# A change to a kernel

A Trainium2 kernel in raw Bass. Each change is traced through the code before it is run; then its result is given, and at the end why.

## The inputs

From the reference program:

~~~python
kernel_name = 'mk_gnn_preln_d2_gnn_r8_d3d61d'
~~~

The reference program's inputs, by name, type and shape:

~~~text
x: float32 [1250, 1024]
src: int32 [20000]
dst: int32 [20000]
edge_weight: float32 [20000]
L0_gnn_wenc: float32 [500, 1024]
L0_gnn_benc: float32 [500]
L0_gnn_wdec: float32 [1024, 500]
L0_gnn_bdec: float32 [1024]
L0_gnn_conv_weight: float32 [500, 500]
L0_gnn_lin_weight: float32 [500, 500]
L1_gnn_W: float32 [1024, 1024]
L1_gnn_b: float32 [1024]
~~~

## The kernel

This version passes the check below. Parts that the changes do not touch are left out, as marked.

~~~python
from contextlib import ExitStack
import concourse.bass as bass
from concourse import mybir
ALU = mybir.AluOpType
ACT = mybir.ActivationFunctionType
AX = mybir.AxisListType.X
F32 = mybir.dt.float32
F32R = mybir.dt.float32r
F16 = mybir.dt.float16
BF16 = mybir.dt.bfloat16
I32 = mybir.dt.int32
U32 = mybir.dt.uint32
NODES, D, F, EDGES = 1250, 1024, 500, 20000
P = 128
T = 10
KD = D // P
KF = 4
FP = KF * P
B = 2 * P
NB = 5
S = 500
NS = 3
W = 25
NW = NODES // W
WS = S // W
WC = W * T
SUB = 5
SD = W // SUB
KC = SD * T
ROWS = NODES // SD
EP = 125
RG = ROWS // EP
ALIGN = 16
ROW = 128
HC = EDGES // ALIGN // EP
CH = EDGES // EP
RING = 3
UNITS = 4
STG = 4
PIECE = 5
XBANKS = 6
LATE = 2
XRING = 6
WPARTS = 3
LAG = 2
SIGS = 4
FIRST = 6
AHEAD = 2
OPEN = 4.0
PAIR = 2
IDLE = (20, 4, 4, 4, 2)
EARLY = [(0, 0, k) for k in range(3)] + [(1, 0, k) for k in range(3)] + [(0, 1, 0), (0, 1, 1), (0, 0, 3), (0, 1, 2), (0, 1, 3)]
EARLY += [(0, 0, 4), (0, 1, 4), (0, 0, 5), (0, 1, 5), (0, 0, 6), (0, 1, 6), (1, 0, 3), (0, 0, 7), (0, 1, 7), (1, 0, 4), (1, 0, 5), (1, 0, 6), (1, 0, 7)]
HSCALE = 1024.0
BY_DMA = 3
XSCALE = 1024.0
MAGIC = 12582912.0
EPS = 1e-5
KEY, SLO, W1, W2, W3 = range(5)
NODESP = P * T
HK = KD // 2
LEFTS = 4
ZCOLS = 2 * P * NB
PRODUCTS = (
    ((0, 1), 0, (0, 0)),
    ((0, 0), 1, (0, 0)),
    ((0, 0), 1, (1, 0)),
    ((1, 0), 1, (1, 1)),
    ((0, 1), 1, (0, 1)),
    ((0, 0), 2, (1, 1)),
    ((1, 1), 2, (1, 0)),
)
NP = len(PRODUCTS)
HALVED = [("o", NP - 2, NB - 1), ("o", NP - 1, NB - 1)]
FINAL = {out: p for p, (_, _, out) in enumerate(PRODUCTS)}
CHAIN = {p: max([q for q in range(p) if PRODUCTS[q][1] == PRODUCTS[p][1]], default=None) for p in range(NP)}
LEFT_SUMS = {2: ((0, 0), (1, 0), (0, 0)), 4: ((0, 1), (0, 1), (0, 0)), 5: ((0, 0), (1, 1), (0, 0))}
RIGHTS = (
    (3, (0, 1), (0, 0)),
    (2, (1, 1), "before"),
    (6, (1, 0), "before"),
    (5, (1, 1), (0, 1)),
    (4, (1, 1), None),
    (0, (1, 0), None),
    (1, (0, 0), None),
)
NK = len(RIGHTS) - 2
RIGHT_AT = ((1, 2), (1, 13), (13, 14), (24, 24), (None, 25), (None, 34), (None, 36))
TRADES = ((0, 2), (1, None), (2, 3), (None, 4), (3, None), (4, 5), (None, 6))
def tile_rows(t):
    return min(P, NODES - P * t)
def feat_rows(f):
    return min(P, F - P * f)
def block_cols(b):
    return min(B, NODES - B * b)
def agg_cols(n):
    return min(S, NODES - S * n)
def by_dma(s):
    return s[0] == "t" and s[1] >= BY_DMA
def schedule():
    def turn(b):
        return [("t", b, q) for q in range(KD // 2)]
    def statistics(b):
        return [("stats", 2 * b), ("stats", 2 * b + 1), ("var", 2 * b, 2 * b + 2), ("scale", 2 * b, 2 * b + 2)]
    def norms(b):
        return [("norm", 2 * b), ("norm", 2 * b + 1)]
    def encoder(b):
        return [("e", b, f) for f in range(KF)]
    def lo(*groups):
        return [("lo", *g) for g in groups]
    def mix(*lists):
        return [s for _, _, s in sorted(((j + 0.5) / len(l), i, s) for i, l in enumerate(lists) for j, s in enumerate(l))]
    cut_we = [("cut", "we", k) for k in range(KD)]
    cut_wc = [("cut", "wc", k) for k in range(KF)]
    cut_wl = [("cut", "wl", k) for k in range(KF)]
    opening = [("swl", 0, f) for f in range(KF)]
    t0, t1, e = turn(0), turn(1), encoder(0)
    first, second, third = statistics(0), statistics(1), statistics(2)
    steps = [("idents",)] + first[:3] + [("stats0", 2)] + first[3:] + [("starts",), second[0], norms(0)[0], second[1], norms(0)[1], second[2], ("pads",)]
    steps += cut_we[:3] + t0[:2] + lo(t0[0]) + [t0[2]] + lo(t0[1]) + [t0[3]] + lo(t0[2], t0[3]) + cut_we[3:]
    steps += [second[3]] + norms(1)
    steps += [third[0], e[0], e[1], t1[0], ("parts",)] + lo(e[0]) + [third[1], t1[1], third[2]] + t1[2:] + norms(2)[:1] + lo(t1[0])
    steps += [third[3]] + lo(e[1], t1[1], t1[2], t1[3]) + [e[2], ("fields",)] + lo(e[2]) + [e[3]] + norms(2)[1:]
    dense = []
    def both(block):
        return [p for g in block for p in (g, ("lo", *g))]
# ... lines 127 to 138 left out
    def due(w):
        return w + OPEN * (NW - w) / NW
    stream = [(0, ("hot", 0)), (0, ("hot", 1))]
    for w in range(NW):
        stream += [(due(w), ("win", w))]
        j = w - WS - STG
        if j >= 0 and j % 3 == 0 and j // 3 < WS // PIECE:
            stream += [(due(w), ("piece", j // 3))]
        if w + 2 < NW:
# ... lines 148 to 150 left out
    for i, s in enumerate(dense + [("end",)]):
        while stream and i >= begin and (stream[0][0] * total <= spent * NW or s[0] == "end"):
            if stream[0][1] == ("hot", 0):
                steps += [("lo", *g) for g in late]
                late = []
            steps += [stream.pop(0)[1]]
            if len(late) > LAG:
                steps += [("lo", *late.pop(0))]
        if s[0] != "end":
            steps += [s]
            if i >= begin:
                spent += s[0] in ("e", "g", "swl")
        if s[0] in ("e", "g", "t", "edges") and not by_dma(s):
            late += [s]
        if len(late) > LAG:
            steps += [("lo", *late.pop(0))]
    steps += [("lo", *g) for g in late]
    steps += [("general",)]
    sums = list(range(T))
    for n in range(NS):
        if n:
            steps += [("swl", n, f) for f in range(KF)]
        units = [("unit", n, k) for k in range(T)]
        steps += units[:AHEAD] + (opening[2:] if n == 0 else [])
        for k in range(T):
            steps += units[k + AHEAD:k + AHEAD + 1]
            steps += [("sk", n, k)]
            if n == 0:
                steps += [("degree", k)] + ([("flip", k)] if k < T - 2 else [])
            if (n, k) == (1, 0):
                steps += [("degrees",), ("row",), ("flip", T - 2), ("flip", T - 1)]
            if n == 1 and k > 2:
                steps += [("rowsum", sums.pop(0)) for _ in range(1 if k in (4, 6) else 2) if sums]
            if n == NS - 1 and k % 2 and k > 1:
                steps += [("cut", "wd", k // 2 - 1)]
        if n + 1 < NS:
            steps += [("raw", n + 1)] + ([("load", "wd")] if n == 1 else [])
        steps += [("s", n)]
    for t in range(T):
        steps += [("p", t), ("stats1", t), ("roots1", t), ("norm1", t)]
        if t:
            steps += [("h1lo", t - 1)]
    steps += [("h1lo", T - 1), ("load", "w1")]
    steps += [("layer1",), ("bias",)]
    shares = [("share", t) for t in range(T)]
    products = [(p, b) for p in range(NP) for b in range(NB)]
    for b in range(NB):
        for f in range(KD):
            steps += [("z", b, f)]
            if b < 3 and f % 2:
                steps += shares[:1]
                shares = shares[1:]
            here = KD * b + f
            for i, (_, _, minus) in enumerate(RIGHTS):
                if minus and RIGHT_AT[i][0] == here:
                    steps += [("mix", i, k) for k in range(HK)]
            for i in range(len(RIGHTS)):
                if RIGHT_AT[i][1] == here:
                    steps += [("right", i, k) for k in range(HK)]
        steps += [("fold", b)]
        if b >= NB - LEFTS + 1:
            steps += [("left", *products[b - NB + LEFTS - 1])]
    steps += [("trade",)]
    for i, (p, b) in enumerate(products):
        steps += [("sum", *s) for s in products[i + LEFTS:i + LEFTS + 1] if s[0] in LEFT_SUMS]
        steps += [("left", *s) for s in products[i + LEFTS - 1:i + LEFTS]]
        steps += [("o", p, b)]
        if b == NB - 1 and p + 2 < NP:
            steps += [("fetch", p + 2)]
    return steps
def build(nc, x, edge_rows, heads_dst, nat_src, nat_dst, nat_w,
          wenc, benc, wdec, wconv, wlin, w1, b1, out):
    adj = nc.dram_tensor("adj_scratch", (P, NW, WC), F32).ap()
    rest = nc.dram_tensor("rest_scratch", (P, T, NODES), F16).ap()
    row = nc.dram_tensor("row_scratch", (T, P), F32).ap()
    kept = nc.dram_tensor("right_scratch", (NK, P, 2, HK, D // 2), F32).ap()
    STEPS = schedule()
    banks_of, before_in_bank, accs, frees, his, last, turns = {}, {}, {}, {}, {}, {}, {}
    def bank_for(g, first, n):
        i = turns.get((first, n), 0)
        turns[first, n] = i + 1
        banks_of[g] = first + i % n
        before_in_bank[g] = last.get(banks_of[g])
        last[banks_of[g]] = g
    dense = (0, XBANKS)
    for s in STEPS:
        if s[0] == "p":
            if dense != (0, 8):
                turns[0, 8] = XBANKS
            dense = (0, 8)
        if s[0] == "swl":
            bank_for(("s", s[1], s[2]), *dense)
# ... lines 243 to 264 left out
        elif s[0] == "lo":
            frees[s[1:]] = len(frees)
    nth = {(p, b): p * NB + b for p in range(NP) for b in range(NB)}
    sums = {s: i + 1 for i, s in enumerate([s for s in STEPS if s[0] in ("fold", "sum")])}
    mixes = {s[1:]: i + 1 for i, s in enumerate([s for s in STEPS if s[0] == "mix"])}
    made = {p: i for i, (p, _, _) in enumerate(RIGHTS)}
    cuts = {s: i for i, s in enumerate([s for s in STEPS if s[0] == "cut"])}
    with ExitStack() as ctx:
        base = (nc.sbuf_base + 31) // 32 * 32
        def at(name, shape, dt, off):
            n = 1
            for s in shape[1:]:
                n *= s
            assert base + off + n * (2 if dt in (F16, BF16) else 4) <= nc.sbuf_usable_end, name
            return nc.alloc_sbuf_tensor_at(name, shape, dt, offset=base + off)
        def sem(name):
            return ctx.enter_context(nc.semaphore(name))
        top = [0]
        def small(name, shape, dt):
            n = 1
            for s in shape[1:]:
                n *= s
            off = top[0]
            top[0] += (n * (2 if dt in (F16, BF16) else 4) + 31) // 32 * 32
            return at(name, shape, dt, off)
# ... lines 290 to 316 left out
        csum = small("csum", [P, T], F32)
        cb = small("cb", [P, T], F32)
        minus_half = small("minus_half", [P, 2], F32)
        epsc = small("epsc", [P, 1], F32)
# ... lines 321 to 326 left out
        R_HT = (top[0] + 31) // 32 * 32
        R_C = R_HT + 40000
        R_H0T = R_HT + 4 * KD * ZCOLS + 4 * 8192 + 1024
        R_STG = R_H0T + 32768
        R_RAW = R_STG + 4000 + SIGS * B * 4
        R_G = R_RAW + 20000
        R_OX = R_G + 40960
        R_X = R_OX + (RING * SUB * (256 + 8 * KC) + 31) // 32 * 32
        R_END = R_X + 4 * 4096
        assert R_C + 32768 <= R_H0T and base + R_END <= nc.sbuf_usable_end, (base + R_END, nc.sbuf_usable_end)
        hT = [at(f"hT{i}", [P, KF, NODES], F32R, R_HT + 20000 * i) for i in range(2)]
        cnt = at("cnt", [P, T, NODESP], F16, R_C)
        h0T = [[at(f"h0T{b}{i}", [P, KD, B], F32R, R_H0T + 16384 * b + 8192 * i) for i in range(2)] for b in range(2)]
        stage = at("stage", [P, STG, WC], F32, R_STG)
        sig = at("sig", [P, SIGS, B], F32, R_STG + 4000)
        o_src = at("o_src", [128, RING, SUB, 128], BF16, R_OX)
        o_key = at("o_key", [128, RING, SUB, 1 + WPARTS, KC], BF16, R_OX + RING * SUB * 256)
        we = [at(f"we{i}", [P, KD, F], F32R, R_G + 16000 * i) for i in range(2)]
        h0 = [at(f"h0_{i}", [P, D], F32, R_X + 4096 * i if i < 4 else R_G + 32768 + 4096 * (i - 4)) for i in range(XRING)]
        edges = at("edges", [EP, RG, 3, ROW], I32, R_RAW)
        er = [at(f"er{i}", [EP, RG, ROW], F32, R_RAW + 3072 + 1024 * i) for i in range(5)]
        fld = at("fld", [EP, 5, RG, ROW], BF16, R_RAW + 3072 + 1024 * 5)
        heads_i = at("heads_i", [EP, HC], I32, R_RAW + 10752)
        heads = at("heads", [EP, HC], F32, R_RAW + 10880)
        firsts = at("firsts", [EP, ROWS], F16, R_RAW + 11008)
        x16 = [at(f"x16_{i}", [P, 2, D], F16, R_RAW + 11776 + 4096 * i) for i in range(2)]
        h16T = at("h16T", [P, 2, KD, B], F16, R_RAW)
        before = at("before", [EP, HC, ROWS], F16, R_C)
        wc = [at(f"wc{i}", [P, KF, F], F32R, R_X + 8000 * i) for i in range(2)]
        g_ = [at(f"g{i}", [P, T, F], F32R, R_G + 20000 * i) for i in range(2)]
        wl = [at(f"wl{i}", [P, KF, F], F32R, R_H0T + 8000 * i) for i in range(2)]
        units = [at(f"unit{i}", [P, UNITS, S], F32R, R_H0T + 16384 + 8000 * i) for i in range(2)]
        gen_i = [at(f"gen_i{i}", [EP, CH], I32, R_H0T + 16384 + 640 * i) for i in range(2)]
        gen = [at(f"gen{i}", [EP, CH], F32, R_H0T + 16384 + 640 * (2 + i)) for i in range(13)]
        gen16 = at("gen16", [EP, CH], BF16, R_H0T + 16384 + 640 * 15)
        gen_src = [at(f"gen_src{i}", [EP, 128], BF16, R_OX + 256 * i) for i in range(1 + WPARTS)]
        gen_key = at("gen_key", [EP, WC], BF16, R_OX + 1024)
        rest16 = [at(f"rest16_{i}", [P, WC], F16, R_STG + 2016 + 512 * i) for i in range(2)]
        weighted = at("weighted", [P, NODES], F16, R_STG)
        raw = at("raw", [P, WS, T, W], F32, R_RAW)
        a2 = at("a2", [P, T, NODESP], F16, R_OX)
        st = hT
        wd = [at("wd_hi", [P, KF, D], F32R, R_C + 16384), at("wd_lo", [P, KF, D], F32R, R_C)]
        x1_at = [4096 * i for i in range(4)] + [R_RAW - R_H0T + 3616 + 4096 * i for i in range(4)] + [R_RAW - R_H0T - 480, 16384]
        x1 = [at(f"x1_{t}", [P, D], F32, R_H0T + o) for t, o in enumerate(x1_at)]
        relu1 = at("relu1", [P, 2, D], F32, R_H0T + 20480)
        b1_bc = at("b1_bc", [P, D], F32, R_H0T + 29696)
        bt = at("bt", [P, D], F32, R_H0T + 33792)
        assert R_H0T + 58368 <= R_G
        h1 = [at("h1_hi", [P, T, D], F16, R_G), at("h1_lo", [P, T, D], F16, R_G + 20480)]
        zs = at("zs", [P, KD, ZCOLS], F32, R_HT)
        right_at = R_HT + 4 * KD * ZCOLS
        both = [at(f"right{i}", [P, 2, HK, D // 2], F32R, right_at + 16384 * i) for i in range(2)]
        right = [[both[i][:, j, :, :] for j in range(2)] for i in range(2)]
        second, whole = [[at(f"{n}{i}", [P, HK, D // 2], F32, right_at + 16384 * i + 8192 * j) for i in range(2)]
                        for j, n in enumerate(("second", "whole"))]
        left_at = R_H0T + 20480
        left = [at(f"left{j}", [P, LEFTS, HK, P], F32R, left_at + 2048 * LEFTS * j) for j in range(2)]
        assert right_at + 32768 <= R_H0T and left_at + 4096 * LEFTS <= R_RAW - 480
        cut_of = {
            "we": (at("we_raw", [P, KD, F], F32, R_G + 16000), we),
            "wc": (at("wc_raw", [P, KF, F], F32, R_X + 8000), wc),
            "wl": (at("wl_raw", [P, KF, F], F32, R_H0T + 8000), wl),
            "wd": (at("wd_raw", [P, KF, D], F32, R_C), wd),
        }
        bank = [ctx.enter_context(nc.psum_tensor(f"bank{i}", [128, 512], F32)) for i in range(8)]
        wbank = bank[XBANKS:]
        heads_in = sem("heads_in")
        heads_ready = sem("heads_ready")
        before_ready = sem("before_ready")
        rows_in = sem("rows_in")
        benc_in = sem("benc_in")
        b1_in = sem("b1_in")
        x_in = [sem(f"x_in{t}") for t in range(T)]
        cut_in = {n: sem(f"{n}_in") for n in ("wc", "wl", "wd")}
        we_in = [sem(f"we_in{i}") for i in range(2)]
        w1_in = [sem(f"w1_in{i}") for i in range(len(RIGHTS))]
        kept_out = [sem(f"kept_out{i}") for i in range(NK)]
        kept_in = {p: sem(f"kept_in{p}") for p in range(2, NP)}
        zs_ready = sem("zs_ready")
        pad_ready = sem("pad_ready")
        summed = sem("summed")
        left_hi = sem("left_hi")
        left_ready = sem("left_ready")
        mixed = sem("mixed")
        right_hi = sem("right_hi")
# ... lines 413 to 461 left out
        h1_hi_ready = sem("h1_hi_ready")
        h1_ready = sem("h1_ready")
        cb_ready = sem("cb_ready")
        bt_ready = sem("bt_ready")
        xo_ready = sem("xo_ready")
        row_out = sem("row_out")
        row_in = sem("row_in")
# ... lines 469 to 483 left out
        def acc_done(eng, g):
            eng.wait_ge(acc_ready, accs[g] + 1)
        def hi_done(eng, g):
            eng.wait_ge(hi_ready, his[g] + 1)
        def read_done(eng, g):
            if g[0] == "z":
                eng.wait_ge(zs_ready, KD * g[1] + g[2] + 1)
            else:
                eng.wait_ge(bank_free, frees[g] + 1)
        def cut_done(eng, name, k):
            eng.wait_ge(cut_ready[name], k + 1)
        def cut_lo(eng, ops, s):
            raw_w, parts = cut_of[s[1]]
            eng.wait_ge(cut_hi, cuts[s] + 1)
            ops.tensor_tensor(parts[1][:, s[2], :], raw_w[:, s[2], :], parts[0][:, s[2], :].bitcast(F32),
                              ALU.subtract).then_inc(cut_ready[s[1]], 1)
        def loaded(eng, name, k):
            eng.wait_ge(we_in[k * 2 // KD] if name == "we" else cut_in[name], 16)
        def side(b, place):
            t, h = place
            return zs[:, HK * h:HK * (h + 1), P * (2 * b + t):P * (2 * b + t + 1)]
        def slot_of(i):
            return (i + 1) % 2
        def halves(s):
            if s in HALVED:
                return [((*s, i), slice(256 * i, 256 * (i + 1))) for i in range(2)]
            return [(s, slice(0, 512))]
        def left_free(eng, p, b):
            i = nth[p, b] - LEFTS
            if i >= 0:
                acc_done(eng, halves(("o", i // NB, i % NB))[-1][0])
        @block.sync
        def _(sp):
            def rows(a, t):
                return a[P * t:P * t + tile_rows(t), :]
            def load_raw(n, done):
                sp.dma_start(raw[:, 0:agg_cols(n) // W, :, :].rearrange("p w s d -> p w (s d)"),
                             adj[:, WS * n:WS * n + agg_cols(n) // W, :]).then_inc(done, 16)
# ... lines 522 to 529 left out
            for s in STEPS:
# ... lines 531 to 548 left out
                elif s[0] == "turn":
# ... lines 550 to 557 left out
                    for i in range(2):
                        sp.dma_start(h16T[:, i, :, P * j:P * (j + 1)], x16[t % 2][:, i, :], transpose=True).then_inc(turned[t], 16)
                elif s[0] == "t" and s[2] == KD // 2 - 1 and not by_dma(s):
                    acc_done(sp, s)
                    for t in range(2 * s[1] + XRING, min(2 * s[1] + XRING + 2, T)):
# ... lines 563 to 569 left out
                elif s[:2] == ("load", "w1"):
                    def fourth(h):
                        return w1[512 * h[0]:512 * (h[0] + 1), 512 * h[1]:512 * (h[1] + 1)].rearrange("(k p) f -> p k f", p=P)
                    def bring(i):
                        _, first, minus = RIGHTS[i]
                        sp.dma_start(whole[slot_of(i)][:], fourth(first)).then_inc(w1_in[i], 16)
                        if minus and minus != "before":
                            sp.dma_start(second[slot_of(i)][:], fourth(minus)).then_inc(w1_in[i], 16)
                    acc_done(sp, ("p", T - 1, 1))
# ... lines 579 to 622 left out
                elif s == ("s", NS - 1):
                    sp.wait_ge(wl_used, NS)
                    for t in range(T):
                        if t == 4:
                            sp.wait_ge(unit_ready, T * NS)
                        if t == T - 1:
                            acc_done(sp, ("s", NS - 1, KF - 1))
                        sp.dma_start(x1[t][0:tile_rows(t), :], rows(x, t)).then_inc(xb_in[t], 16)
                    sp.wait_ge(rows_summed, T)
                    sp.dma_start(b1_bc[:], b1.broadcast_to([P, D])).then_inc(b1_in, 16)
                elif s[0] == "layer1":
                    read_done(sp, ("p", T - 1, 1))
# ... lines 635 to 643 left out
                elif s[0] == "o":
                    p, b = s[1:]
                    t, i = PRODUCTS[p][2]
                    if FINAL[t, i] == p:
                        for g, c in halves(s):
                            cols = slice(512 * i + c.start, 512 * i + c.stop)
                            read_done(sp, g)
                            sp.dma_start(rows(out, 2 * b + t)[:, cols], x1[2 * b + t][0:tile_rows(2 * b + t), cols]).then_inc(out_done, 16)
            sp.wait_ge(out_done, 16 * (2 * T + len(HALVED)))
        @block.gpsimd
        def _(pool):
            def iota(o, pattern, first, step):
                nc.gpsimd.iota(o, pattern, base=first, channel_multiplier=step,
                               allow_small_or_imprecise_dtypes=True).then_inc(iotas, 1)
            iota(lane[:], [[1, 128]], 0, 0)
            iota(pcol[:], [[0, 1]], 0, 1)
            iota(firsts[:], [[SD, ROWS]], 0, 0)
            nc.gpsimd.memset(mv[:], 1.0).then_inc(iotas, 1)
            iota(wbase[:], [[-SD * EP, RG]], 0, -SD)
            iota(iota_s[:], [[1, 128]], 0, 0)
            iota(iota_k[:], [[1, WC]], 1, 0)
            nc.gpsimd.memset(epsc[:], EPS).then_inc(iotas, 1)
            nc.gpsimd.memset(ones[:], 1.0).then_inc(iotas, 1)
            nc.gpsimd.memset(half16[:], 0.5).then_inc(iotas, 1)
            nc.gpsimd.memset(minus_half[:], -0.5).then_inc(iotas, 1)
            pool.wait_ge(iotas, 11)
            for s in STEPS:
                if s[0] == "starts":
                    pool.wait_ge(starts_ready, 1)
                    for j in range(RG):
                        nc.gpsimd.indirect_dma_start(edges[:, j, :, :].rearrange("p f e -> p (f e)"), None, edge_rows,
                                                     bass.IndirectOffsetOnAxis(ap=start[:, j:j + 1], axis=0)).then_inc(rows_in, 16)
                elif s[0] == "pads":
                    pool.wait_ge(rstd_ready, 2)
                    nc.gpsimd.memset(hT[0][96:128, KF - 1, :].bitcast(F32), 1.0).then_inc(bias_rows, 1)
                    nc.gpsimd.memset(hT[1][96:128, KF - 1, :].bitcast(F32), 0.0).then_inc(bias_rows, 1)
                    pool.wait_ge(bias_rows, 2)
                    nc.gpsimd.memset(cnt[:, :, NODES:NODESP], 0.0).then_inc(blank, 1)
                elif s[0] == "var":
                    t0, t1 = s[1:]
                    pool.wait_ge(var_ready, t0 // 2 + 1)
                    nc.gpsimd.tensor_tensor(std[:, t0:t1], dis[:, t0:t1], minus_half[:, 0:t1 - t0], ALU.pow).then_inc(power_ready, 1)
                    if t0:
                        y, q, var = std[:, t0:t1], dsq[:, t0:t1], dis[:, t0:t1]
                        done = 5 * (t0 // 2 - 1)
                        pool.wait_ge(power_ready, t0 // 2 + 1)
                        nc.gpsimd.tensor_tensor(q, y, y, ALU.mult).then_inc(newton, 1)
                        pool.wait_ge(newton, done + 1)
                        nc.gpsimd.tensor_tensor(q, q, var, ALU.mult).then_inc(newton, 1)
                        nc.gpsimd.tensor_scalar(nbias[:, t0:t1], mv[:, t0:t1, 0], -1.0, None, ALU.mult).then_inc(newton, 1)
                        pool.wait_ge(newton, done + 2)
                        times = XSCALE if t0 >= 2 * BY_DMA else 1.0
                        nc.gpsimd.tensor_scalar(q, q, -0.5 * times, 1.5 * times, ALU.mult, ALU.add).then_inc(newton, 1)
                        pool.wait_ge(newton, done + 4)
                        nc.gpsimd.tensor_tensor(rstd[:, t0:t1], q, y, ALU.mult).then_inc(newton, 1)
                        pool.wait_ge(newton, done + 5)
                        nc.gpsimd.tensor_tensor(nbias[:, t0:t1], nbias[:, t0:t1], rstd[:, t0:t1], ALU.mult).then_inc(rstd_ready, 1)
                elif s[0] == "general":
                    pool.wait_ge(missed_ready, 1)
                    m = pool.value_load(missed[0:1, 0:1], min_val=0, max_val=1)
                    with pool.If(m != 0):
                        pool.wait_ge(stage_ready, NW)
                        nc.gpsimd.memset(dacc[:], 0.0).then_inc(gen_deg, 1)
                        with pool.Fori(0, NW) as w:
                            pool.wait_ge(gen_deg, w + 1)
                            pool.wait_ge(gen_stage, 3 * w + 3)
                            nc.gpsimd.tensor_tensor(dacc[:], dacc[:], stage[:, 1, :], ALU.add).then_inc(gen_deg, 1)
                        pool.wait_ge(gen_deg, NW + 1)
                    pool.wait_ge(stage_ready, NW)
                elif s == ("load", "w1"):
                    acc_done(pool, ("p", T - 1, 1))
                    nc.gpsimd.memset(zs[:, :, NODES:ZCOLS], 0.0).then_inc(pad_ready, 1)
                elif s[0] == "z" and s[2] == 0:
                    b = s[1]
                    m = pool.value_load(missed[0:1, 0:1], min_val=0, max_val=1)
                    with pool.If(m != 0):
                        acc_done(pool, ("z", b - 1, KD - 1) if b else ("p", T - 1, 1))
                        pool.wait_ge(rest_sums, 1)
                        nc.gpsimd.dma_start(a2_rest[:, :, 0:block_cols(b)], rest[:, :, B * b:B * b + block_cols(b)]).then_inc(rest_again, 16)
                        pool.wait_ge(rest_again, 16 * (b + 1))
                    pool.wait_ge(stage_ready, NW)
                elif s[0] == "share":
                    t = s[1]
                    n = tile_rows(t)
                    pool.wait_ge(bt_ready, t + 1)
                    pool.wait_ge(h1_ready, T)
                    nc.gpsimd.tensor_tensor(x1[t][0:n, :], x1[t][0:n, :], bt[0:n, :], ALU.add).then_inc(xo_ready, 1)
        @block.scalar
        def _(act):
            act.wait_ge(iotas, 11)
            nc.scalar.activation(csum[:, 0:1], epsc[:], ACT.Sigmoid)
            act.wait_ge(heads_in, 16)
            nc.scalar.activation(heads[:], heads_i[:], ACT.Copy, bias=-0.5, scale=-1.0).then_inc(heads_ready, 1)
            act.wait_ge(heads_ready, 1)
            for c in range(HC):
                ins = nc.scalar.activation(before[:, c, :], firsts[:], ACT.Sign, bias=heads[:, c:c + 1])
            ins.then_inc(before_ready, 1)
            for s in STEPS:
                if s[0] == "norm":
                    t = s[1]
                    n = tile_rows(t)
                    act.wait_ge(rstd_ready, t // 2 + 1)
                    if t >= 2 * BY_DMA:
                        if t >= 2 * BY_DMA + 2:
                            act.wait_ge(turned[t - 2], 32)
                        nc.scalar.activation(x16[t % 2][0:n, 0, :], h0[t % XRING][0:n, :], ACT.Relu, bias=nbias[0:n, t:t + 1],
                                             scale=rstd[0:n, t:t + 1])
                    nc.scalar.activation(h0[t % XRING][0:n, :], h0[t % XRING][0:n, :], ACT.Relu, bias=nbias[0:n, t:t + 1],
                                         scale=rstd[0:n, t:t + 1]).then_inc(relu_ready, 1)
                elif s[0] == "roots1":
                    t = s[1]
                    n = tile_rows(t)
                    act.wait_ge(mv_ready, T + t + 1)
                    nc.scalar.activation(std[0:n, t:t + 1], mv[0:n, t:t + 1, 1], ACT.Sqrt, bias=epsc[0:n, :]).then_inc(std_ready, 1)
                elif s[0] == "degrees":
                    act.wait_ge(deg_sums, 1)
                    nc.scalar.activation(dsq[:], deg[:], ACT.Sqrt).then_inc(dsq_ready, 1)
                elif s[0] == "cut":
                    raw_w, parts = cut_of[s[1]]
                    loaded(act, s[1], s[2])
                    nc.scalar.copy(parts[0][:, s[2], :], raw_w[:, s[2], :]).then_inc(cut_hi, 1)
                elif s[0] == "t":
                    b, q = s[1:]
                    n = block_cols(b)
                    if b >= 2:
# ... lines 769 to 777 left out
                elif s[0] == "e":
# ... lines 779 to 787 left out
                    nc.scalar.activation(hT[0][0:m, f, B * b:B * b + n], bank[banks_of[s]][0:m, 0:n], ACT.Sigmoid,
                                         bias=benc_c[0:m, f:f + 1], scale=unscale)
                    nc.scalar.activation(sig[0:m, i, 0:n], bank[banks_of[s]][0:m, 0:n], ACT.Sigmoid,
                                         bias=benc_c[0:m, f:f + 1], scale=unscale).then_inc(sig_ready, 1)
                elif s[0] == "g":
                    t = s[1]
# ... lines 794 to 796 left out
                elif s[0] == "parts":
                    act.wait_ge(rows_in, 16 * RG)
                    sf, df, a = [e[:] for e in er[0:3]]
                    nc.scalar.copy(fld[:, W1, :, :], edges[:, :, 2, :].bitcast(F32))
                    nc.scalar.activation(a, edges[:, :, 0, :], ACT.Copy, bias=-(P - 1) / (2.0 * P), scale=1.0 / P)
                    nc.scalar.copy(df, edges[:, :, 1, :])
                    nc.scalar.copy(sf, edges[:, :, 0, :]).then_inc(parts_ready, 1)
# ... lines 804 to 838 left out
                        act.wait_ge(raw_again, 16)
                    act.wait_ge(stage_ready, NW)
                elif s[0] == "unit":
                    n, k = s[1:]
                    u = n * T + k
                    act.wait_ge(raw_in[n], 16 if n else 16 * WS // PIECE)
                    if u >= UNITS:
                        act.wait_ge(unit_used, u - UNITS + 1)
                    if u == 0:
                        acc_done(act, ("e", NB - 1, KF - 1))
                    c = agg_cols(n)
                    nc.scalar.copy(units[0][:, u % UNITS, 0:c].rearrange("p (w d) -> p w d", d=W),
                                   raw[:, 0:c // W, k, :]).then_inc(unit_hi, 1)
                elif s[0] == "s":
                    n = s[1]
                    c = agg_cols(n)
                    for f in range(KF):
                        g = ("s", n, f)
                        acc_done(act, g)
                        nc.scalar.copy(st[0][0:feat_rows(f), f, S * n:S * n + c], bank[banks_of[g]][0:feat_rows(f), 0:c]).then_inc(hi_ready, 1)
                elif s[0] == "norm1":
                    t = s[1]
                    n = tile_rows(t)
                    act.wait_ge(rstd_ready, T // 2 + t + 1)
                    nc.scalar.activation(h1[0][0:n, t, :], x1[t][0:n, :], ACT.Relu, bias=nbias[0:n, t:t + 1],
                                         scale=rstd[0:n, t:t + 1]).then_inc(h1_hi_ready, 1)
                    if t >= 2:
                        act.wait_ge(h1_ready, t - 1)
                    nc.scalar.activation(relu1[0:n, t % 2, :], x1[t][0:n, :], ACT.Relu, bias=nbias[0:n, t:t + 1],
                                         scale=rstd[0:n, t:t + 1]).then_inc(relu_ready, 1)
                elif s[0] == "z":
                    b, f = s[1:]
                    n = block_cols(b)
                    acc_done(act, s)
                    nc.scalar.copy(zs[:, f, B * b:B * b + n], bank[banks_of[s]][:, 0:n]).then_inc(zs_ready, 1)
                elif s[0] == "left":
                    p, b = s[1:]
                    left_free(act, p, b)
                    if p == 3:
                        act.wait_ge(summed, sums["fold", b])
                    elif p in LEFT_SUMS:
                        act.wait_ge(summed, sums["sum", p, b])
                    else:
                        act.wait_ge(zs_ready, KD * (b + 1))
                    if b == NB - 1:
                        act.wait_ge(pad_ready, 1)
                    nc.scalar.copy(left[0][:, nth[p, b] % LEFTS, :, :], side(b, PRODUCTS[p][0])).then_inc(left_hi, 1)
                elif s[0] == "right":
                    i, k = s[1:]
                    if (i, k) in mixes:
                        act.wait_ge(mixed, mixes[i, k])
                    else:
                        act.wait_ge(w1_in[i], 16)
                    nc.scalar.copy(right[slot_of(i)][0][:, k, :], whole[slot_of(i)][:, k, :]).then_inc(right_hi, 1)
                elif s[0] == "share":
                    t = s[1]
                    n = tile_rows(t)
                    act.wait_ge(cb_ready, 1)
                    act.wait_ge(b1_in, 16)
                    if t >= 1:
                        act.wait_ge(xo_ready, t)
                    nc.scalar.activation(bt[0:n, :], b1_bc[0:n, :], ACT.Copy, scale=cb[0:n, t:t + 1]).then_inc(bt_ready, 1)
        @block.vector
        def _(dve):
            chain = [0]
            v = nc.vector
            def link(ins):
                chain[0] += 1
                ins.then_inc(vec, 1)
                dve.wait_ge(vec, chain[0])
            def divide(o, tmp, a, n):
                link(v.tensor_scalar(tmp, a, 1.0 / n, -(n - 1) / (2.0 * n), ALU.mult, ALU.add))
                link(v.tensor_scalar(o, tmp, MAGIC, MAGIC, ALU.add, ALU.subtract))
            def statistics(t, src, n, rows, parts=(0, 1)):
                for i in parts:
                    if n > 1 and i == 0:
                        dve.wait_ge(mv_ready, n - 1)
                    ins = v.bn_stats(stats[0:rows, t % 2, i, :], src[:, 512 * i:512 * (i + 1)])
                if parts == (0,):
                    return
                link(ins)
                v.bn_aggr(mv[0:rows, t, :], stats[0:rows, t % 2, :, :].rearrange("p a b -> p (a b)")).then_inc(mv_ready, 1)
            def norm1(t):
                n = tile_rows(t)
                dve.wait_ge(mv_ready, T + t + 1)
                dve.wait_ge(std_ready, t + 1)
                r, m = rstd[0:n, t:t + 1], nbias[0:n, t:t + 1]
                link(v.reciprocal(r, std[0:n, t:t + 1]))
                link(v.tensor_tensor(r, r, dis_s[0:n, t:t + 1], ALU.mult))
                v.scalar_tensor_tensor(m, mv[0:n, t, 0:1], -1.0, r, ALU.mult, ALU.mult).then_inc(rstd_ready, 1)
            dve.wait_ge(iotas, 2)
            v.tensor_scalar(ident[:], lane[:], pcol[:], None, ALU.is_equal).then_inc(idents, 1)
            dve.wait_ge(iotas, 4)
            for s in STEPS:
                if s[0] == "stats":
                    t = s[1]
                    n = tile_rows(t)
                    dve.wait_ge(x_in[t], 16)
                    statistics(t, h0[t % XRING][0:n, :], t, n, (1,) if ("stats0", t) in STEPS else (0, 1))
                elif s[0] == "stats0":
# ... lines 939 to 950 left out
                elif s[0] == "var":
# ... lines 952 to 954 left out
                    v.tensor_scalar(dis[:, t0:t1], mv[:, t0:t1, 1], EPS, None, ALU.add).then_inc(var_ready, 1)
                elif s[0] == "scale" and s[1] == 0:
                    t0, t1 = s[1:]
                    y, q, var = std[:, t0:t1], dsq[:, t0:t1], dis[:, t0:t1]
# ... lines 959 to 1045 left out
                        def glink(ins):
                            n[0] += 1
                            ins.then_inc(gen_fields, 1)
                            dve.wait_ge(gen_fields, n[0])
# ... lines 1050 to 1063 left out
                        def keyed(m_, rel, hi_, width):
                            v.tensor_scalar(a, rel, 0.0, None, ALU.is_ge).then_inc(gen_fields, 1)
                            dve.wait_ge(gen_fields, m_ + 1)
                            v.scalar_tensor_tensor(a, rel, float(width), a, ALU.is_lt, ALU.mult).then_inc(gen_fields, 1)
                            dve.wait_ge(gen_fields, m_ + 2)
                            v.scalar_tensor_tensor(d_, hi_, float(width), rel, ALU.mult, ALU.add).then_inc(gen_fields, 1)
                            dve.wait_ge(gen_fields, m_ + 3)
                            v.scalar_tensor_tensor(key, d_, 1.0, a, ALU.add, ALU.mult).then_inc(gen_fields, 1)
# ... lines 1072 to 1152 left out
                elif s[0] == "p":
# ... lines 1154 to 1156 left out
                    for i in range(2):
                        g = ("p", t, i)
                        half = slice(512 * i, 512 * (i + 1))
                        acc_done(dve, g)
                        v.tensor_tensor(x1[t][0:n, half], bank[banks_of[g]][0:n, :], x1[t][0:n, half], ALU.add).then_inc(bank_free, 1)
                elif s[0] == "stats1":
                    t = s[1]
                    read_done(dve, ("p", t, 1))
                    statistics(t, x1[t][0:tile_rows(t), :], T + t, tile_rows(t))
                elif s[0] == "norm1":
                    norm1(s[1])
                elif s[0] == "h1lo":
# ... lines 1169 to 1171 left out
                    dve.wait_ge(h1_hi_ready, t + 1)
                    v.tensor_tensor(h1[1][0:n, t, :], relu1[0:n, t % 2, :], h1[0][0:n, t, :], ALU.subtract).then_inc(h1_ready, 1)
                elif s[0] == "rowsum":
                    k = s[1]
# ... lines 1176 to 1181 left out
                elif s[0] == "bias":
                    dve.wait_ge(rows_summed, T)
                    m = dve.value_load(missed[0:1, 0:1], min_val=0, max_val=1)
                    with dve.If(m != 0):
# ... lines 1186 to 1190 left out
                        dve.wait_ge(rest_summed, 2)
                    v.tensor_tensor(cb[:], csum[:], dis[:], ALU.mult).then_inc(cb_ready, 1)
                elif s[0] == "fold":
                    b = s[1]
# ... lines 1195 to 1215 left out
                elif s[0] == "left":
                    p, b = s[1:]
                    slot = nth[p, b] % LEFTS
                    dve.wait_ge(xo_ready, T)
                    dve.wait_ge(left_hi, nth[p, b] + 1)
                    v.tensor_tensor(left[1][:, slot, :, :], side(b, PRODUCTS[p][0]), left[0][:, slot, :, :].bitcast(F32),
                                    ALU.subtract).then_inc(left_ready, 1)
                elif s[0] == "right":
                    i, k = s[1:]
                    dve.wait_ge(right_hi, HK * i + k + 1)
                    if i + 1 < len(RIGHTS) and RIGHTS[i + 1][2] == "before":
                        dve.wait_ge(mixed, mixes[i + 1, k])
                    v.tensor_tensor(right[slot_of(i)][1][:, k, :], whole[slot_of(i)][:, k, :],
                                    right[slot_of(i)][0][:, k, :].bitcast(F32), ALU.subtract).then_inc(right_ready, 1)
                elif s[0] == "o":
# ... lines 1231 to 1234 left out
                    if p:
                        read_done(dve, halves(("o", p - 1, b))[-1][0])
                    dve.wait_ge(xo_ready, t + 1)
                    for g, c in halves(s):
                        acc_done(dve, g)
                        xs = x1[t][0:n, 512 * i + c.start:512 * i + c.stop]
                        v.scalar_tensor_tensor(xs, bank[banks_of[g]][0:n, 0:c.stop - c.start], dis_u[0:n, t:t + 1], xs,
                                               ALU.mult, ALU.add).then_inc(bank_free, 1)
        @block.tensor
        def _(pe):
            def take(g):
                if before_in_bank[g] is not None:
                    read_done(pe, before_in_bank[g])
                elif banks_of[g] >= XBANKS:
                    pe.wait_ge(stage_ready, NW)
                return bank[banks_of[g]]
            def product(o, lhs, rhs, first, last):
                pe.matmul(o, lhs[0], rhs[0], start=first, stop=False, skip_group_check=True)
                pe.matmul(o, lhs[0], rhs[1], start=False, stop=False, skip_group_check=True)
                return pe.matmul(o, lhs[1], rhs[0], start=False, stop=last, skip_group_check=True)
            def layer1_z(o, b, f, tiles, parts):
                c = block_cols(b)
                for k in tiles:
                    n = tile_rows(k)
                    pe.wait_ge(h1_ready, k + 1)
                    pe.wait_ge(flipped, 16 * T)
                    for part in parts:
# ... lines 1262 to 1264 left out
                        for i in range(2):
                            ins = pe.matmul(o, h1[i][0:n, k, 128 * f:128 * (f + 1)], moving,
                                            start=(k == 0 and part == 0 and i == 0),
                                            stop=(k == T - 1 and part == parts[-1] and i == 1),
                                            skip_group_check=True)
                return ins
            def layer1(parts):
                for s in STEPS[STEPS.index(("layer1",)) + 1:]:
                    if s[0] == "bias":
                        if len(parts) > 1:
# ... lines 1275 to 1277 left out
                            for b in range(NB):
                                pe.wait_ge(rest_in, 16 * (b + 1))
                                for k in range(T):
                                    n = tile_rows(k)
                                    for t in range(2 * b, 2 * b + 2):
                                        ins = pe.matmul(o[0:tile_rows(t), 2 * t:2 * t + 2],
                                                        a2_rest[0:n, k, P * (t - 2 * b):P * (t - 2 * b) + tile_rows(t)],
                                                        dis16[0:n, k, :], start=(b == 0 and k == 0 and t == 0), stop=(k == T - 1),
                                                        skip_group_check=True)
                                ins.then_inc(rest_used if b < NB - 1 else rest_sums, 1)
                            pe.wait_ge(cb_ready, 1)
                    elif s[0] == "z":
                        b, f = s[1:]
                        c = block_cols(b)
                        if b == 0 and f < FIRST:
                            if f == 0:
                                banks = []
# ... lines 1295 to 1301 left out
                    elif s[0] == "o":
                        p, b = s[1:]
                        slot = nth[p, b] % LEFTS
                        pe.wait_ge(left_ready, nth[p, b] + 1)
                        if p < 2:
                            pe.wait_ge(right_ready, HK * (made[p] + 1))
                        else:
                            pe.wait_ge(kept_in[p], 16)
                        for g, c in halves(s):
# ... lines 1311 to 1315 left out
                            for k in range(HK):
                                ins = product(o[:, 0:c.stop - c.start], [left[j][:, slot, k, :] for j in range(2)],
                                              [right[p % 2][j][:, k, c] for j in range(2)], CHAIN[p] is None and k == 0, k == HK - 1)
                            ins.then_inc(acc_ready, 1)
            def idle(n):
                for i in range(n):
                    pe.matmul(bank[XBANKS - 1][:, 0:WC], iota_s[:], iota_k[:], start=(i == 0), stop=(i == n - 1), skip_group_check=True)
# ... lines 1323 to 1325 left out
            for j in range(RG):
                for c in range(HC):
                    ins = pe.matmul(wbank[1][0:EP, 2 * ROWS + 2 + j:2 * ROWS + 3 + j], before[:, c, EP * j:EP * (j + 1)], half16[0:EP, :],
                                    start=(j == 0 and c == 0), stop=(c == HC - 1), skip_group_check=True)
            ins.then_inc(starts_acc, 1)
            idle(IDLE[1])
# ... lines 1332 to 1335 left out
            for s in STEPS:
                if s[0] == "edges":
                    pe.wait_ge(fields_ready, 1)
                    pe.wait_ge(idents, 2)
                    for i, (o, c) in enumerate(((wbank[0], 0), (wbank[0], ROWS), (wbank[1], 0), (wbank[1], ROWS), (take(s), 0))):
                        for j in range(RG):
                            ins = pe.matmul(o[:, c + EP * j:c + EP * (j + 1)], fld[:, i, j, :], identb[0:EP, 0:EP],
                                            start=(c == 0 and j == 0), stop=True, skip_group_check=True)
                        if i == 3:
                            ins.then_inc(fields_turned, 1)
# ... lines 1346 to 1348 left out
                elif s[0] == "win":
# ... lines 1350 to 1361 left out
                    ins.then_inc(pair_used, 1)
                elif s[0] == "t" and not by_dma(s):
                    b, q = s[1:]
                    o = take(s)
# ... lines 1366 to 1379 left out
                elif s[0] == "e":
                    b, f = s[1:]
                    if b == 0 and f < PAIR:
                        group = range(PAIR) if f == 0 else ()
                    else:
# ... lines 1385 to 1424 left out
                        def pair(k, first):
                            pe.wait_ge(gen_pair, k + 1)
                            key, o = gen_key[:], wbank[0]
                            pe.matmul(o[:, 0:WC], gen_src[0][:], key, start=first, stop=False, skip_group_check=True)
                            for part in gen_src[1:]:
                                ins = pe.matmul(o[:, WC:2 * WC], part[:], key, start=False, stop=False, skip_group_check=True)
                            ins.then_inc(gen_used, 1)
                        def counted(k, first):
                            pe.wait_ge(gen_pair, k + NW * CH + 1)
                            pe.matmul(wbank[0][:, 0:WC], gen_src[0][:], gen_key[:], start=first, stop=False,
                                      skip_group_check=True).then_inc(gen_used, 1)
# ... lines 1436 to 1493 left out
def kernel(**inputs):
# ... lines 1495 to 1498 left out
    def rows(v, pad):
        v = np.concatenate([v, np.full(ROW + ALIGN, pad, v.dtype)]).view(np.int32)
        return np.lib.stride_tricks.sliding_window_view(v, ROW)[0:EDGES + ALIGN:ALIGN]
    def natural(v):
        return np.ascontiguousarray(v.reshape(EP, CH))
    def padded(v):
        return np.ascontiguousarray(np.concatenate([v, np.zeros((FP - len(v), *v.shape[1:]), v.dtype)]))
# ... lines 1506 to 1517 left out
    args = [nc.dram_tensor(n, v.shape, mybir.dt.from_np(v.dtype), kind="ExternalInput").ap() for n, v in arrays.items()]
    out = nc.dram_tensor("out", (NODES, D), F32, kind="ExternalOutput").ap()
# ... lines 1520 to 1523 left out
~~~

## The check

Each version is built for the chip and then run in the instruction-level simulator with its race detector on. The run must end, and the outputs must be finite and agree with the reference within bounds. A version can fail by a data race, a semaphore race, a deadlock, NaN or inf, wrong values, a read of memory that it has not written, or a refusal by the build. The simulator fills memory that was never written with NaN and refuses most reads of bytes that still belong to an earlier tile.

## Change 1, to the kernel above

~~~diff
--- before.py
+++ after.py
@@ -85,6 +85,7 @@
     (1, (0, 0), None),
 )
 NK = len(RIGHTS) - 2
+SHARE_AT = (1, 2, 6, 7, 8, 9, 11, 12, 13, 14)
 RIGHT_AT = ((1, 2), (1, 13), (13, 14), (24, 24), (None, 25), (None, 34), (None, 36))
 TRADES = ((0, 2), (1, None), (2, 3), (None, 4), (3, None), (4, 5), (None, 6))
 def tile_rows(t):
@@ -197,10 +198,9 @@
     for b in range(NB):
         for f in range(KD):
             steps += [("z", b, f)]
-            if b < 3 and f % 2:
-                steps += shares[:1]
-                shares = shares[1:]
             here = KD * b + f
+            if here in SHARE_AT:
+                steps += [shares.pop(0)]
             for i, (_, _, minus) in enumerate(RIGHTS):
                 if minus and RIGHT_AT[i][0] == here:
                     steps += [("mix", i, k) for k in range(HK)]
@@ -371,7 +371,7 @@
         x1 = [at(f"x1_{t}", [P, D], F32, R_H0T + o) for t, o in enumerate(x1_at)]
         relu1 = at("relu1", [P, 2, D], F32, R_H0T + 20480)
         b1_bc = at("b1_bc", [P, D], F32, R_H0T + 29696)
-        bt = at("bt", [P, D], F32, R_H0T + 33792)
+        bt = [at("bt0", [P, D], F32, R_H0T + 33792), at("bt1", [P, D], F32, R_H0T + 20480)]
         assert R_H0T + 58368 <= R_G
         h1 = [at("h1_hi", [P, T, D], F16, R_G), at("h1_lo", [P, T, D], F16, R_G + 20480)]
         zs = at("zs", [P, KD, ZCOLS], F32, R_HT)
@@ -727,7 +727,7 @@
                     n = tile_rows(t)
                     pool.wait_ge(bt_ready, t + 1)
                     pool.wait_ge(h1_ready, T)
-                    nc.gpsimd.tensor_tensor(x1[t][0:n, :], x1[t][0:n, :], bt[0:n, :], ALU.add).then_inc(xo_ready, 1)
+                    nc.gpsimd.tensor_tensor(x1[t][0:n, :], x1[t][0:n, :], bt[t % 2][0:n, :], ALU.add).then_inc(xo_ready, 1)
         @block.scalar
         def _(act):
             act.wait_ge(iotas, 11)
@@ -874,6 +874,8 @@
                 elif s[0] == "left":
                     p, b = s[1:]
                     left_free(act, p, b)
+                    if nth[p, b] == 0:
+                        act.wait_ge(xo_ready, T)
                     if p == 3:
                         act.wait_ge(summed, sums["fold", b])
                     elif p in LEFT_SUMS:
@@ -895,9 +897,11 @@
                     n = tile_rows(t)
                     act.wait_ge(cb_ready, 1)
                     act.wait_ge(b1_in, 16)
-                    if t >= 1:
-                        act.wait_ge(xo_ready, t)
-                    nc.scalar.activation(bt[0:n, :], b1_bc[0:n, :], ACT.Copy, scale=cb[0:n, t:t + 1]).then_inc(bt_ready, 1)
+                    if t >= 2:
+                        act.wait_ge(xo_ready, t - 1)
+                    if t == 1:
+                        act.wait_ge(h1_ready, T)
+                    nc.scalar.activation(bt[t % 2][0:n, :], b1_bc[0:n, :], ACT.Copy, scale=cb[0:n, t:t + 1]).then_inc(bt_ready, 1)
         @block.vector
         def _(dve):
             chain = [0]
~~~

### Trace

1. The hunks in order.
   - `SHARE_AT = (1, 2, 6, 7, 8, 9, 11, 12, 13, 14)` is new.
   - The `z` loop issues a share at those values of `here`.
   - `bt` becomes two buffers, with `bt1` at R_H0T+20480.
   - The Pool share reads `bt[t % 2]`.
   - The ACT `left` step gains a wait on `xo_ready` at `nth == 0`.
   - The ACT share waits `xo_ready` at t-1 from t=2, adds an `h1_ready` wait at t=1, and writes `bt[t % 2]`.

2. Schedule: can `shares.pop(0)` run dry, or can shares be left over? `SHARE_AT` has 10 distinct entries, and `here` = 8b+f covers 0..39 once each. That gives ten pops from a list of T=10. Share 0 comes at here 1, share 1 at 2, share 2 at 6, share 3 at 7, shares 4 and 5 at 8 and 9, and shares 6..9 at 11..14. Every share is issued exactly once, in order of t. Part of `schedule` is left out, but this loop is printed.

3. Bytes, relative to R_H0T. R_STG is 32768 and R_RAW is 32768+4000+4096 = 40864. The tiles in this region are:
   - `x1[0..3]` at 0..16384
   - `x1[9]` at 16384..20480
   - `relu1` at 20480..28672
   - `b1_bc` at 29696..33792
   - `bt0` at 33792..37888
   - `x1[8]` at 40384..44480
   - `x1[4..7]` at 44480..60864
   - `left[0]`, four slots of 2048 bytes, at 20480..28672
   - `left[1]` at 28672..36864

   `bt1` takes 20480..24576. It therefore lies over `relu1` slot 0 and over `left[0]` slots 0 and 1, and it touches neither `x1[9]` nor `b1_bc`. No new space is claimed.

4. Does `bt1` overwrite `relu1` while it is still read? The readers are the DVE `h1lo` subtractions, each followed by `.then_inc(h1_ready, 1)`. The first `bt1` write is ACT share 1, after `if t == 1: act.wait_ge(h1_ready, T)`. At 10, every `h1lo` has completed. Each of them depended on the ACT write of `relu1`, so those writes are over too. Older users of the bytes, such as `units`, ended before `relu1` took them, as in the earlier layout. The wait is placed before the write.

5. Is each buffer free before it is written again? Take ACT share t, with `act.wait_ge(xo_ready, t - 1)`.
   - At t=2 it writes `bt0` and waits for 1, which is Pool share 0, the reader of `bt0`.
   - At t=3 it writes `bt1` and waits for 2, which is Pool share 1.
   - At t=6 it waits for 5, so shares 0..4 are done and `bt0`'s last reader, share 4, is among them.
   - At t=9 it waits for 8, so shares 0..7 are done, and share 7 read `bt1`.

   The count needs Pool completions in order. The Trainium skill's "GPSIMD Engine Reference" says an instruction completes only when all eight cores are done, and "TensorE: Matmul & The Clock Gate" says each Q7 is strict FIFO. Share t-1 therefore cannot complete as a whole before share t-2. All increments of `xo_ready` come from Pool, so no foreign increment can meet the wait.

6. Does Pool read the right buffer after its writer? It waits `bt_ready` at t+1. ACT increments once per share, in order on one strict FIFO queue. Share 0 needs 1, share 5 needs 6 and share 9 needs 10. Two ACT shares may now run ahead, but they have different parity. The rows agree: both sides use `0:n` with n = `tile_rows(t)`, which is 98 for t=9, so no unwritten row is read.

7. Consecutive Pool shares have no wait between them. The skill warns that Q7 cores do not form a barrier. Share t reads and writes `x1[t]` and reads one `bt` buffer. Share t+1 uses a different `x1` tile and only reads the other `bt`. No byte written by one is read by the next, so that warning does not bite here.

8. Does `left[0]` overwrite `bt1`? The first left is product (0,0), added after `("fold", 2)`, when here is 23. Its ACT code now has `if nth[p, b] == 0: act.wait_ge(xo_ready, T)`. At 10, Pool share 9 has read `bt1` and ACT's own writes are complete. Later lefts follow on the ACT queue. `left[1]` overlies `b1_bc` and `bt0`. Its DVE writer has `dve.wait_ge(xo_ready, T)`, which also implies that all ACT reads of `b1_bc` are finished.

9. Can that wait deadlock? All shares are issued by here 14, before here 23 on both ACT and Pool. ACT is in step order, so it has already produced `bt_ready` = 10. Pool needs only `bt_ready` and `h1_ready`, plus its `z` steps.

10. Pool `z` steps between shares, in the branch `m != 0`: at (1,0), here 8, Pool waits for accumulation of (0,7). Shares 0..3 precede it. ACT share 4 at here 8 needs `xo_ready` 3, and share 5 at here 9 needs 4, both supplied before that block. ACT share 6 at here 11 needs 5, so it needs Pool share 4, which lies after the block. Pool's block needs z(0,7), which ACT has already drained. At (2,0), here 16, nothing of the shares remains. With `m == 0` only `stage_ready` is waited for. No cycle forms.

11. ACT share 1 waits `h1_ready` 10, and those DVE steps lie before `layer1` and need only earlier ACT norms. Share 0 waits on `cb_ready` and `b1_in` at here 1, the same place as before. The right copies at here 2 follow share 1, which does not wait on `mixed`, and DVE's printed steps wait on `xo_ready` only for left and output work.

12. Are Pool's updates of `x1[t]` still ordered? `pool.wait_ge(h1_ready, T)` remains, covering the norm reads. The DVE output step waits `xo_ready` at t+1 before it modifies `x1[t]`. Earlier timing of the shares changes neither wait.

13. The placement of `a2_rest` is left out. It belongs to the branch on `missed`. Its use continues through b=4 while `left[0]` slots 0 and 1 are filled from fold 2, so sharing bytes with `bt1` would already collide with `left`. The verdict does not rest on it. The operands are legal: fp32 SBUF tiles of unchanged shape, and Pool touches no PSUM.

14. Weighing: no fault has turned up. The riskiest new access is the ACT write of `bt1` over `relu1` slot 0, closed by `act.wait_ge(h1_ready, T)`. Next is `left[0]` over `bt1`, closed by `act.wait_ge(xo_ready, T)`. The version is expected to pass, with a small remainder for the unseen lines.

Verdict before the run: it passes the check (chance of passing: 91 in 100).

### Result

The version passed the check.

## Why change 1 passed

A near version failed with a data race:

~~~text
RaceCondition: Single-core race (core 0)
WRITE(left0_177) without proper synchronization with prior op READ(bt1_167) which is Pool instruction #61, but this WRITE is only synchronized with Pool instructions through #59.
Prior Instruction I-713 :  PL TensorTensor wait:S[h1_ready]>=10 out=[dt.float32@x1_9_163_set:[[1024, 98], [1, 1024]]] in=[dt.float32@x1_9_163_set:[[1024, 98], [1, 1024]], dt.float32@bt1_167_set:[[1024, 98], [1, 1024]]] op=AluOpType.add  update:S[xo_ready]++1
Current Instruction I-1600 : ACT TensorCopy wait:S[zs_ready]>=8 out=[dt.float32r@left0_177_set:[[2048, 128], [1, 512]]] in=[dt.float32@zs_170_set+5120:[[10240, 128], [1280, 4], [1, 128]]]  update:S[left_hi]++1
~~~

From that version to this one:

~~~diff
--- before.py
+++ after.py
@@ -875,4 +875,6 @@
                     p, b = s[1:]
                     left_free(act, p, b)
+                    if nth[p, b] == 0:
+                        act.wait_ge(xo_ready, T)
                     if p == 3:
                         act.wait_ge(summed, sums["fold", b])
~~~

`bt1` starts at `R_H0T + 20480`, which is also `left_at`, so its 4096 bytes lie under slots 0 and 1 of `left[0]`. Before the change the only `bt` lay at 33792, clear of `left[0]`, so the ACT `left` step needed no wait on Pool's shares.

The last odd share is t=9. ACT issues its `bt1` write after `act.wait_ge(xo_ready, t - 1)`, that is 8, which proves Pool shares 0 to 7. The later `left` copy for (0,0) otherwise waits only for `zs_ready` at `KD * (b + 1)` = 8, which says nothing about Pool.

The near version's message shows exactly this. I-1600 writes `left0` with `zs_ready>=8`. Its write is synchronized with Pool only through #59, while I-713, Pool #61, reads `bt1` and `x1_9`. Two instructions are uncovered, shares 8 and 9, and share 9 is the one that reads `bt1`.

The added `act.wait_ge(xo_ready, T)` at `nth[p, b] == 0` requires all ten shares. Later lefts follow it on the same ACT queue. The rule comes from the code and the message: an overlay written by one engine needs a wait that covers its last reader on another engine. The start of `bt1` over `relu1` is covered separately by `act.wait_ge(h1_ready, T)` at t=1; removing that line is not run.

On a chip. No chip run of this version is shown, and a pass in the simulator leaves that open.

The trace in hindsight. The forecast was right. Step 8 decided it: `left[0]` over `bt1`, closed by the `xo_ready` wait at 10, the pair the near version's message names. Step 4 closes the `relu1` side soundly. Step 12 has false words. Step 12 says "Earlier timing of the shares", but share 2 moves from here 5 to here 6 and share 3 stays at 7; shares 1 and 4 to 9 do move earlier. Its conclusion stands on the two waits it names. Step 13 cannot see where `a2_rest` lies: it infers from the printed uses that `a2_rest` cannot share bytes with `bt1` because `left` would already collide. The pass settles the doubts over `bt` reuse and deadlock for the simulated run; it does not show which branch on `missed` ran.

To carry over. When a second buffer is laid over bytes that a later tile reuses, check that the first writer of that later tile waits for the buffer's last reader, since a ring wait of t - 1 leaves the final two reads uncovered.
